# A change to a kernel

A Trainium2 kernel in raw Bass. Each change is traced through the code before it is run; then its result is given, and at the end why.

## The inputs

From the reference program:

~~~python
kernel_name = 'mk_conv_seq_d1_conv_nchw256_db4037'
_drawn_inputs = setup_inputs
def setup_inputs(seed: int = 0):
    np.random.seed(seed)
    _w = jnp.asarray
    def _rec_inputs():
        import jax
        import jax.numpy as jnp
        _gk = jax.random.key(seed)
        x = -7.109e-05 + 0.9999 * jax.random.normal(jax.random.fold_in(_gk, 1), (16, 256, 128, 128), jnp.float32)
        return x
    x = _rec_inputs()
    def _L0_conv_setup():
        import jax, jax.numpy as jnp
        import numpy as np
        EPS = 1e-12
        NUM_CLASSES = 80
        def _l2_normalize(x, axis):
            n = jnp.sqrt(jnp.sum(x * x, axis=axis, keepdims=True))
            return x / jnp.maximum(n, EPS)
        key = jax.random.key(seed)
        k1, k2, k3, k4 = jax.random.split(key, 4)
        B, C, H, W = (16, 256, 128, 128)
        N = NUM_CLASSES
        features = jax.random.normal(k1, (B, C, H, W), dtype=jnp.float32)
        centroids = jax.random.normal(k2, (N, C), dtype=jnp.float32)
        fc_w = jax.random.normal(k3, (C, C, 1, 1), dtype=jnp.float32) * 0.02
        fc_b = jax.random.normal(k4, (C,), dtype=jnp.float32) * 0.01
        return {'features': features, 'centroids': centroids, 'fc_w': fc_w, 'fc_b': fc_b}
    _L0_conv_all = _L0_conv_setup()
    _L0_conv_in = {k: v for k, v in _L0_conv_all.items() if k in ('centroids', 'fc_w', 'fc_b', )}
    del _L0_conv_all
    return {
        "x": x,
        "L0_conv_centroids": _L0_conv_in["centroids"],
        "L0_conv_fc_w": _L0_conv_in["fc_w"],
        "L0_conv_fc_b": _L0_conv_in["fc_b"],
    }
def setup_inputs(seed=0):
    import zlib
    import numpy as np
    out = dict(_drawn_inputs(seed))
    spreads = {}
    factors = {}
    for name, (base, spread) in spreads.items():
        noise = np.random.default_rng([zlib.crc32(name.encode()), seed]).standard_normal(out[name].shape)
        drawn = base * np.exp(spread * noise) if base else spread * noise
        out[name] = jnp.asarray(drawn.astype(out[name].dtype))
    for name, factor in factors.items():
        out[name] = (out[name] * factor).astype(out[name].dtype)
    return out
~~~

## The kernel

This version passes the check below.

~~~python
from contextlib import ExitStack
import concourse.bass as bass
from concourse import mybir
FP32 = mybir.dt.float32
FP32R = mybir.dt.float32r
BF16 = mybir.dt.bfloat16
I32 = mybir.dt.int32
U32 = mybir.dt.uint32
ALU = mybir.AluOpType
ACT = mybir.ActivationFunctionType
AX_X = mybir.AxisListType.X
EPS = 1e-12
def centre_smoothing_conv_kernel(nc, x, centroids, fc_w, fc_b, out):
    B, C, H, W = x.shape
    N = centroids.shape[0]
    O = fc_w.shape[0]
    P = 128
    KC = C // P
    OC = O // P
    PIX = 512
    T = PIX // P
    BLOCKS = H * W // PIX
    U = 4
    GROUPS = BLOCKS // U
    CX = C + 2
    TOTAL = B * BLOCKS
    GATHER = BLOCKS
    BLEND = BLOCKS + 2
    CONV = BLOCKS + 3
    STORE = BLOCKS + 4
    RING = BLOCKS + 4
    RING_GROUPS = RING // U
    x_v = x.rearrange("b (k p) h w -> b p k (h w)", p=P)
    out_v = out.rearrange("b (k p) h w -> b p k (h w)", p=P)
    table = nc.dram_tensor("centre_table", [N, C], FP32, kind="Internal").ap()
    ctx = ExitStack()
    with ctx:
        def sb(name, shape, dt=FP32):
            return ctx.enter_context(nc.sbuf_tensor(name, shape, dt))
        def pb(name, shape, dt=FP32):
            return ctx.enter_context(nc.psum_tensor(name, shape, dt))
        def sem(name):
            return ctx.enter_context(nc.semaphore(name))
        image = sb("image", [P, RING, T, C])
        index = sb("index", [P, RING, T], U32)
        stage = sb("stage", [P, 2, KC, PIX])
        x_hi = sb("x_hi", [P, T, CX], FP32R)
        x_lo = sb("x_lo", [P, T, C], FP32R)
        mask = sb("mask", [P, T, N], FP32R)
        tied = sb("tied", [P, T, N], BF16)
        rank = sb("rank", [P, T, N], BF16)
        order = sb("order", [P, T, N], BF16)
        best = sb("best", [P, T])
        best_rank = sb("best_rank", [P, T])
        rows = sb("rows", [P, U, T], U32)
        blend = sb("blend", [P, U, T, C])
        square = sb("square", [P, T, C], BF16)
        distance = sb("distance", [P, 2, T])
        alpha = sb("alpha", [P, 2, T])
        y_hi = sb("y_hi", [P, KC, PIX], FP32R)
        y_lo = sb("y_lo", [P, KC, PIX], FP32R)
        result = sb("result", [P, 2, OC, PIX])
        centre = sb("centre", [N, C])
        count = sb("count", [N, 2])
        class_t = sb("class_t", [P, KC, N])
        w_hi = sb("w_hi", [P, KC, O], FP32R)
        w_lo = sb("w_lo", [P, KC, O], FP32R)
        bias = sb("bias", [P, OC])
        ident = sb("ident", [P, P])
        norm = sb("norm", [N, 6])
        cent_in = blend[0:N, 0, 0, :]
        cent_sq = blend[0:N, 1, 0, :]
        w_in = blend[:, 2, 0:KC, :]
        order_i = blend[:, 3].rearrange("p t c -> p (t c)")[:, 0:T * N].bitcast(I32)
        xt_ps = pb("xt_ps", [P, T, C])
        yt_ps = pb("yt_ps", [P, KC, PIX])
        conv_ps = pb("conv_ps", [P, OC, PIX])
        sim_ps = pb("sim_ps", [P, T, N])
        sum_bank = pb("sum_bank", [P, PIX])
        sum_ps = sum_bank[0:N, 0:CX]
        s_const = sem("s_const")
        s_in = sem("s_in")
        s_setup_act = sem("s_setup_act")
        s_setup_dve = sem("s_setup_dve")
        s_setup_pe = sem("s_setup_pe")
        s_load = [sem(f"s_load{n}") for n in range(2)]
        s_gather = [sem(f"s_gather{n}") for n in range(U)]
        s_store = [sem(f"s_store{n}") for n in range(2)]
        s_table = sem("s_table")
        s_rows = [sem(f"s_rows{n}") for n in range(2)]
        s_sim = sem("s_sim")
        s_xt = sem("s_xt")
        s_best = sem("s_best")
        s_mask = sem("s_mask")
        s_index = sem("s_index")
        s_kept = sem("s_kept")
        s_hi = sem("s_hi")
        s_lo = sem("s_lo")
        s_sum = sem("s_sum")
        s_cchain = sem("s_cchain")
        s_centre = sem("s_centre")
        s_delta = sem("s_delta")
        s_dist = sem("s_dist")
        s_alpha = sem("s_alpha")
        s_y = sem("s_y")
        s_yt = sem("s_yt")
        s_y_hi = sem("s_y_hi")
        s_y_lo = sem("s_y_lo")
        s_conv = sem("s_conv")
        s_result = sem("s_result")
        block = ctx.enter_context(nc.Block())
        def done(n, each=1):
            return (n + 1) * each
        def landed(n):
            return (n + 1) * 16
        def behind(b, j, u, lag):
            least = lambda v, low: v if isinstance(v, int) else low
            return least(b, 2) * BLOCKS + least(j, 1) * U + u >= lag
        def live(b, j, u, lag):
            if not isinstance(b, int):
                return True
            if isinstance(j, int):
                return 0 <= b * BLOCKS + j * U + u - lag < TOTAL
            if b == 0:
                return lag < U
            return b < B or lag >= BLOCKS
        def schedule(eng, step):
            def group(b, j):
                for u in range(U):
                    step(b, j, u)
            def image_steps(b):
                group(b, 0)
                with eng.Fori(1, GROUPS) as j:
                    group(b, j)
            image_steps(0)
            image_steps(1)
            with eng.Fori(2, B) as b:
                image_steps(b)
            image_steps(B)
            group(B, GROUPS)
        def nth(b, j, u):
            return b * BLOCKS + j * U + u
        def ring_group(b, j, ahead=0):
            return (b * GROUPS + j + ahead) % RING_GROUPS
        def blend_place(b, j, u):
            return ring_group(b, j) * U + u + 2 if u < 2 else ring_group(b, j, 1) * U + u - 2
        @block.sync
        def _(sp):
            sp.dma_start(cent_in, centroids).then_inc(s_in, 16)
            sp.dma_start(w_in, fc_w.rearrange("(k p) c h w -> p k (c h w)", p=P)).then_inc(s_in, 16)
            sp.dma_start(bias[:, :], fc_b.rearrange("(k p) -> p k", p=P),
                         allow_slow_non_contiguous=True).then_inc(s_in, 16)
            def step(b, j, u):
                i = nth(b, j, u)
                if live(b, j, u, 0):
                    if behind(b, j, u, 2):
                        sp.wait_ge(s_xt, done(i - 2))
                    sp.dma_start(stage[:, u % 2], x_v[b, :, :, bass.ds((j * U + u) * PIX, PIX)]).then_inc(s_load[u % 2], 16)
                if live(b, j, u, STORE):
                    n = i - STORE
                    b2, j2 = (b - 2, GROUPS - 1) if isinstance(j, int) and j == 0 else (b - 1, j - 1)
                    sp.wait_ge(s_result, done(n, OC))
                    sp.dma_start(out_v[b2, :, :, bass.ds((j2 * U + u) * PIX, PIX)], result[:, u % 2]
                                 ).then_inc(s_store[u % 2], 16)
            schedule(sp, step)
            for slot in range(2):
                sp.wait_ge(s_store[slot], landed(TOTAL // 2 - 1))
        @block.gpsimd
        def _(pool):
            nc.gpsimd.memset(ident[:, :], 0.0).then_inc(s_const, 1)
            pool.wait_ge(s_const, 1)
            nc.gpsimd.affine_select(out=ident[:, :], in_=ident[:, :], compare_op=ALU.not_equal, fill=1.0, base=0,
                                    pattern=[[-1, P]], channel_multiplier=1).then_inc(s_const, 1)
            nc.gpsimd.iota(order_i, pattern=[[0, T], [-1, N]], base=N, channel_multiplier=0).then_inc(s_const, 1)
            pool.wait_ge(s_const, 3)
            nc.gpsimd.tensor_copy(order[:, :, :].rearrange("p t n -> p (t n)"), order_i).then_inc(s_const, 1)
            nc.gpsimd.memset(x_hi[:, :, C:CX].bitcast(FP32), 1.0).then_inc(s_const, 1)
            def step(b, j, u):
                if not live(b, j, u, GATHER):
                    return
                n = nth(b, j, u) - GATHER
                fresh = isinstance(j, int) and j == 0 and u == 0
                if behind(b, j, u, GATHER + U):
                    pool.wait_ge(s_gather[u], landed(T * (b * GROUPS + j - GROUPS) - 1))
                    pool.wait_ge(s_yt, done(n - U, KC))
                if fresh and behind(b, j, u, GATHER + 1):
                    pool.wait_ge(s_gather[U - 1], landed(T * GROUPS * (b - 1) - 1))
                pool.wait_ge(s_index, done(n))
                kept = index[:, bass.ds(ring_group(b, j, 1) * U + u, 1)].rearrange("p a t -> p (a t)")
                nc.gpsimd.tensor_copy(rows[:, u, 0:T // 2], kept[:, 0:T // 2]).then_inc(s_rows[0], 1)
                if fresh:
                    pool.wait_ge(s_const, 5)
                    pool.wait_ge(s_centre, b)
                    pool.dma_start(table, centre[:, :]).then_inc(s_table, 16)
                    pool.wait_ge(s_table, landed(b - 1))
                nc.gpsimd.tensor_copy(rows[:, u, T // 2:T], kept[:, T // 2:T]).then_inc(s_rows[1], 1)
                pool.wait_ge(s_const, 5)
                pool.wait_ge(s_rows[0], done(n))
                pool.wait_ge(s_rows[1], done(n))
                for t in range(T):
                    pool.indirect_dma_start(blend[:, u, t, :], None, table,
                                            bass.IndirectOffsetOnAxis(rows[:, u, t:t + 1], 0)
                                            ).then_inc(s_gather[u], 16)
            schedule(pool, step)
        @block.scalar
        def _(act):
            act.wait_ge(s_in, 48)
            nc.scalar.activation(cent_sq, cent_in, ACT.Square, accum_out=norm[:, 0:1]).then_inc(s_setup_act, 1)
            act.wait_ge(s_setup_act, 1)
            nc.scalar.activation(norm[:, 1:2], norm[:, 0:1], ACT.Sqrt).then_inc(s_setup_act, 1)
            nc.scalar.activation(norm[:, 4:5], norm[:, 0:1], ACT.Exp, scale=-1.0)
            for k in range(KC):
                act.wait_ge(s_setup_pe, k + 1)
                nc.scalar.activation(w_hi[:, k, :], conv_ps[:, k, 0:O], ACT.Copy).then_inc(s_setup_act, 1)
            def step(b, j, u):
                i = nth(b, j, u)
                if live(b, j, u, STORE):
                    n = i - STORE
                    if behind(b, j, u, STORE + 2):
                        act.wait_ge(s_store[u % 2], landed((b * GROUPS + j) * 2 + u // 2 - STORE // 2 - 1))
                    for o in range(OC):
                        act.wait_ge(s_conv, done(n, OC) - OC + o + 1)
                        nc.scalar.activation(result[:, u % 2, o], conv_ps[:, o], ACT.Relu,
                                             bias=bias[:, o:o + 1]).then_inc(s_result, 1)
                if live(b, j, u, CONV):
                    n = i - CONV
                    if behind(b, j, u, CONV + 1):
                        act.wait_ge(s_conv, done(n - 1, OC))
                    for k in range(KC):
                        act.wait_ge(s_yt, done(n, KC) - KC + k + 1)
                        nc.scalar.activation(y_hi[:, k], yt_ps[:, k], ACT.Copy).then_inc(s_y_hi, 1)
                if live(b, j, u, BLEND):
                    n = i - BLEND
                    act.wait_ge(s_delta, done(n))
                    for t in range(T):
                        nc.scalar.activation(square[:, t], blend[:, (u + 2) % U, t], ACT.Square,
                                             accum_out=distance[:, u % 2, t:t + 1]).then_inc(s_dist, 1)
                    act.wait_ge(s_dist, done(n, T))
                    if behind(b, j, u, BLEND + 2):
                        act.wait_ge(s_y, done(n - 2))
                    nc.scalar.activation(alpha[:, u % 2], distance[:, u % 2], ACT.Exp, scale=-1.0 / C).then_inc(s_alpha, 1)
                if live(b, j, u, 0):
                    act.wait_ge(s_xt, done(i))
                    if behind(b, j, u, RING):
                        act.wait_ge(s_y, done(i - RING))
                    nc.scalar.activation(image[:, bass.ds(ring_group(b, j) * U + u, 1)].rearrange("p a t c -> p (a t) c"),
                                         xt_ps[:, :, :], ACT.Copy).then_inc(s_kept, 1)
                    if behind(b, j, u, 1):
                        act.wait_ge(s_sum, done(i - 1))
                    nc.scalar.activation(x_hi[:, :, 0:C], xt_ps[:, :, :], ACT.Copy).then_inc(s_hi, 1)
            schedule(act, step)
        @block.vector
        def _(dve):
            squared, root, r, s = (norm[:, n:n + 1] for n in range(4))
            steps = [0]
            def then(ins):
                steps[0] += 1
                ins.then_inc(s_setup_dve, 1)
                dve.wait_ge(s_setup_dve, steps[0])
            dve.wait_ge(s_setup_act, 2)
            then(nc.vector.tensor_scalar(root, root, EPS, None, ALU.max))
            then(nc.vector.reciprocal(r, root))
            then(nc.vector.tensor_tensor(s, squared, r, ALU.mult))
            then(nc.vector.tensor_tensor(s, s, root, ALU.add))
            then(nc.vector.tensor_scalar(s, s, 0.5, EPS, ALU.mult, ALU.max))
            then(nc.vector.reciprocal(r, s))
            then(nc.vector.tensor_scalar(cent_sq, cent_in, r, None, ALU.mult))
            dve.wait_ge(s_setup_pe, KC + 1)
            then(nc.vector.tensor_copy(class_t[:, :, :], sim_ps[:, 0:KC, :]))
            for k in range(KC):
                dve.wait_ge(s_setup_act, 3 + k)
                then(nc.vector.tensor_tensor(w_lo[:, k, :], conv_ps[:, k, 0:O], w_hi[:, k, :].bitcast(FP32),
                                             ALU.subtract))
            dve.wait_ge(s_const, 5)
            def per_class(v):
                return v.unsqueeze(2).to_broadcast([P, T, N])
            def blended(b, j, u):
                return image[:, bass.ds(blend_place(b, j, u), 1)].rearrange("p a t c -> p (a t) c")
            def step(b, j, u):
                i = nth(b, j, u)
                if live(b, j, u, 1):
                    dve.wait_ge(s_hi, done(i - 1))
                    if behind(b, j, u, 2):
                        dve.wait_ge(s_sum, done(i - 2))
                    nc.vector.tensor_tensor(x_lo[:, :, :], xt_ps[:, :, :], x_hi[:, :, 0:C].bitcast(FP32),
                                            ALU.subtract).then_inc(s_lo, 1)
                if live(b, j, u, BLEND):
                    n = i - BLEND
                    slot = (u + 2) % U
                    dve.wait_ge(s_gather[slot], landed(T * ((b * GROUPS + j) - RING_GROUPS + (u + 2) // U + 1) - 1))
                    dve.wait_ge(s_kept, done(n))
                    nc.vector.tensor_tensor(blend[:, slot], blend[:, slot], blended(b, j, u), ALU.subtract).then_inc(s_delta, 1)
                if live(b, j, u, CONV):
                    n = i - CONV
                    if behind(b, j, u, CONV + 1):
                        dve.wait_ge(s_conv, done(n - 1, OC))
                    for k in range(KC):
                        dve.wait_ge(s_y_hi, done(n, KC) - KC + k + 1)
                        nc.vector.tensor_tensor(y_lo[:, k], yt_ps[:, k], y_hi[:, k].bitcast(FP32),
                                                ALU.subtract).then_inc(s_y_lo, 1)
                if isinstance(j, int) and j == 0 and u == 0 and live(b, j, u, 1):
                    dve.wait_ge(s_sum, done(i - 1))
                    nc.vector.tensor_scalar(count[:, 0:1], sum_ps[:, C:C + 1], 1.0, None, ALU.max).then_inc(s_cchain, 1)
                    dve.wait_ge(s_cchain, b * 2 - 1)
                    nc.vector.reciprocal(count[:, 1:2], count[:, 0:1]).then_inc(s_cchain, 1)
                    dve.wait_ge(s_cchain, b * 2)
                    if behind(b, j, u, BLOCKS + 1):
                        dve.wait_ge(s_table, landed(b - 2))
                    nc.vector.tensor_scalar(centre[:, :], sum_ps[:, 0:C], count[:, 1:2], None, ALU.mult).then_inc(s_centre, 1)
                if live(b, j, u, 0):
                    dve.wait_ge(s_sim, done(i))
                    nc.vector.reduce_max(best[:, :], sim_ps[:, :, :], AX_X).then_inc(s_best, 1)
                    dve.wait_ge(s_best, done(i, 4) - 3)
                    nc.vector.tensor_tensor(tied[:, :, :], sim_ps[:, :, :], per_class(best[:, :]), ALU.is_equal).then_inc(s_best, 1)
                    dve.wait_ge(s_best, done(i, 4) - 2)
                    nc.vector.tensor_tensor(rank[:, :, :], tied[:, :, :], order[:, :, :], ALU.mult).then_inc(s_best, 1)
                    dve.wait_ge(s_best, done(i, 4) - 1)
                    nc.vector.reduce_max(best_rank[:, :], rank[:, :, :], AX_X).then_inc(s_best, 1)
                    dve.wait_ge(s_best, done(i, 4))
                    if behind(b, j, u, 1):
                        dve.wait_ge(s_sum, done(i - 1))
                    nc.vector.tensor_tensor(mask[:, :, :], order[:, :, :], per_class(best_rank[:, :]), ALU.is_equal).then_inc(s_mask, 1)
                    if behind(b, j, u, RING):
                        dve.wait_ge(s_rows[1], done(i - RING))
                    nc.vector.tensor_scalar(index[:, bass.ds(ring_group(b, j) * U + u, 1)].rearrange("p a t -> p (a t)"),
                                            best_rank[:, :], -1.0, float(N), ALU.mult, ALU.add).then_inc(s_index, 1)
                if live(b, j, u, BLEND):
                    n = i - BLEND
                    slot = (u + 2) % U
                    dve.wait_ge(s_alpha, done(n))
                    place = blended(b, j, u)
                    for t in range(T):
                        last = nc.vector.scalar_tensor_tensor(blend[:, slot, t], blend[:, slot, t], alpha[:, u % 2, t:t + 1],
                                                              place[:, t], ALU.mult, ALU.add)
                    last.then_inc(s_y, 1)
            schedule(dve, step)
        @block.tensor
        def _(pe):
            pe.wait_ge(s_in, 48)
            pe.wait_ge(s_const, 5)
            for k in range(KC):
                for o in range(OC):
                    last = nc.tensor.transpose(conv_ps[:, k, o * P:(o + 1) * P], w_in[:, o, k * P:(k + 1) * P], ident[:, :])
                last.then_inc(s_setup_pe, 1)
            pe.wait_ge(s_setup_dve, 7)
            for k in range(KC):
                last = nc.tensor.transpose(sim_ps[:, k, :], cent_sq[:, k * P:(k + 1) * P], ident[0:N, 0:N])
            last.then_inc(s_setup_pe, 1)
            pe.wait_ge(s_setup_act, 4)
            pe.wait_ge(s_setup_dve, 10)
            def add_to_sums(n, first):
                pe.wait_ge(s_mask, done(n))
                pe.wait_ge(s_lo, done(n))
                for t in range(T):
                    nc.tensor.matmul(sum_ps, mask[:, t, :], x_hi[:, t, :], start=(first and t == 0), stop=False,
                                     skip_group_check=True)
                    last = nc.tensor.matmul(sum_ps[:, 0:C], mask[:, t, :], x_lo[:, t, :], start=False, stop=False,
                                            skip_group_check=True)
                last.then_inc(s_sum, 1)
            def step(b, j, u):
                i = nth(b, j, u)
                if live(b, j, u, CONV):
                    n = i - CONV
                    pe.wait_ge(s_y, done(n))
                    if behind(b, j, u, CONV + 1):
                        pe.wait_ge(s_y_lo, done(n - 1, KC))
                    for k in range(KC):
                        for t in range(T):
                            last = nc.tensor.transpose(yt_ps[:, k, t * P:(t + 1) * P], blend[:, (u + 1) % U, t, k * P:(k + 1) * P],
                                                       ident[:, :])
                        last.then_inc(s_yt, 1)
                if live(b, j, u, 0):
                    pe.wait_ge(s_load[u % 2], landed((b * GROUPS + j) * 2 + u // 2))
                    if behind(b, j, u, 1):
                        pe.wait_ge(s_best, done(i - 1, 4) - 2)
                    for t in range(T):
                        for k in range(KC):
                            last = nc.tensor.matmul(sim_ps[:, t, :], stage[:, u % 2, k, t * P:(t + 1) * P], class_t[:, k, :],
                                                    start=(k == 0), stop=(k == KC - 1))
                    last.then_inc(s_sim, 1)
                if live(b, j, u, 1):
                    first = isinstance(j, int) and j == 0 and u == 1
                    if first and behind(b, j, u, BLOCKS):
                        pe.wait_ge(s_centre, b)
                    add_to_sums(i - 1, first)
                if live(b, j, u, 0):
                    if behind(b, j, u, 1):
                        pe.wait_ge(s_lo, done(i - 1))
                    for t in range(T):
                        for k in range(KC):
                            last = nc.tensor.transpose(xt_ps[:, t, k * P:(k + 1) * P], stage[:, u % 2, k, t * P:(t + 1) * P],
                                                       ident[:, :])
                    last.then_inc(s_xt, 1)
                if live(b, j, u, CONV):
                    n = i - CONV
                    if behind(b, j, u, CONV + 1):
                        pe.wait_ge(s_result, done(n - 1, OC))
                    for k in range(KC):
                        pe.wait_ge(s_y_hi, done(n, KC) - KC + k + 1)
                        for o in range(OC):
                            for w in (w_hi, w_lo):
                                nc.tensor.matmul(conv_ps[:, o], w[:, k, o * P:(o + 1) * P], y_hi[:, k],
                                                 start=(k == 0 and w is w_hi), stop=False)
                    for k in range(KC):
                        pe.wait_ge(s_y_lo, done(n, KC) - KC + k + 1)
                        for o in range(OC):
                            last = nc.tensor.matmul(conv_ps[:, o], w_hi[:, k, o * P:(o + 1) * P], y_lo[:, k],
                                                    start=False, stop=(k == KC - 1))
                            if k == KC - 1:
                                last.then_inc(s_conv, 1)
            schedule(pe, step)
_INS = ["x", "L0_conv_centroids", "L0_conv_fc_w", "L0_conv_fc_b"]
def kernel(**inputs):
    import numpy as _np
    import concourse.bacc as _bacc
    from concourse import mybir as _mybir
    from concourse.bass_utils import run_bass_kernel_spmd as _run
    nc = _bacc.Bacc("TRN2", target_bir_lowering=False, num_devices=1)
    arrays, args = {}, []
    for name in _INS:
        a = _np.ascontiguousarray(inputs[name])
        arrays[f"in_{name}_dram"] = a
        args.append(nc.dram_tensor(f"in_{name}_dram", a.shape, _mybir.dt.from_np(a.dtype), kind="ExternalInput").ap())
    shape = inputs["x"].shape
    out_shape = (shape[0], inputs["L0_conv_fc_w"].shape[0], shape[2], shape[3])
    args.append(nc.dram_tensor("out_0_dram", out_shape, _mybir.dt.float32, kind="ExternalOutput").ap())
    centre_smoothing_conv_kernel(nc, *args)
    r = _run(nc, [arrays], core_ids=[0])
    return r.results[0]["out_0_dram"]
~~~

## The check

Each version is built for the chip and then run in the instruction-level simulator with its race detector on. The run must end, and the outputs must be finite and agree with the reference within bounds. A version can fail by a data race, a semaphore race, a deadlock, NaN or inf, wrong values, a read of memory that it has not written, or a refusal by the build. The simulator fills memory that was never written with NaN and refuses most reads of bytes that still belong to an earlier tile.

## Change 1, to the kernel above

~~~diff
--- before.py
+++ after.py
@@ -24,6 +24,7 @@
     GROUPS = BLOCKS // U
     CX = C + 2
     TOTAL = B * BLOCKS
+    ROWS = BLOCKS - 1
     GATHER = BLOCKS
     BLEND = BLOCKS + 2
     CONV = BLOCKS + 3
@@ -83,11 +84,11 @@
         s_setup_act = sem("s_setup_act")
         s_setup_dve = sem("s_setup_dve")
         s_setup_pe = sem("s_setup_pe")
-        s_load = [sem(f"s_load{n}") for n in range(2)]
+        s_load = [sem(f"s_load{n}") for n in range(U)]
         s_gather = [sem(f"s_gather{n}") for n in range(U)]
         s_store = [sem(f"s_store{n}") for n in range(2)]
         s_table = sem("s_table")
-        s_rows = [sem(f"s_rows{n}") for n in range(2)]
+        s_rows = sem("s_rows")
         s_sim = sem("s_sim")
         s_xt = sem("s_xt")
         s_best = sem("s_best")
@@ -140,10 +141,30 @@
             group(B, GROUPS)
         def nth(b, j, u):
             return b * BLOCKS + j * U + u
+        def alone(b, j, u):
+            return live(b, j, u, 0) and not live(b, j, u, CONV)
+        def first_image(b):
+            return isinstance(b, int) and b == 0
+        def stage_of(b, u):
+            if first_image(b) and u >= 2:
+                return blend[:, u].rearrange("p t c -> p (t c)").rearrange("p (k n) -> p k n", k=KC)
+            return stage[:, u % 2]
+        def xt_of(b, j, u):
+            if alone(b, j, u) and u % 2:
+                return yt_ps[:, :, :].rearrange("p k n -> p (k n)").rearrange("p (t c) -> p t c", t=T)
+            return xt_ps[:, :, :]
+        def before(b, j, u):
+            if u:
+                return b, j, u - 1
+            if isinstance(j, int) and j == 0:
+                return (b - 1 if isinstance(b, int) else b), GROUPS - 1, U - 1
+            return b, (j - 1 if isinstance(j, int) else j), U - 1
         def ring_group(b, j, ahead=0):
             return (b * GROUPS + j + ahead) % RING_GROUPS
         def blend_place(b, j, u):
             return ring_group(b, j) * U + u + 2 if u < 2 else ring_group(b, j, 1) * U + u - 2
+        def rows_place(b, j, u):
+            return ring_group(b, j, 1) * U + u + 1 if u + 1 < U else ring_group(b, j, 2) * U
         @block.sync
         def _(sp):
             sp.dma_start(cent_in, centroids).then_inc(s_in, 16)
@@ -153,9 +174,13 @@
             def step(b, j, u):
                 i = nth(b, j, u)
                 if live(b, j, u, 0):
-                    if behind(b, j, u, 2):
-                        sp.wait_ge(s_xt, done(i - 2))
-                    sp.dma_start(stage[:, u % 2], x_v[b, :, :, bass.ds((j * U + u) * PIX, PIX)]).then_inc(s_load[u % 2], 16)
+                    lag = U if first_image(b) else 2
+                    if behind(b, j, u, lag):
+                        sp.wait_ge(s_xt, done(i - lag))
+                    elif u >= 2:
+                        sp.wait_ge(s_const, 5)
+                        sp.wait_ge(s_setup_pe, KC)
+                    sp.dma_start(stage_of(b, u), x_v[b, :, :, bass.ds((j * U + u) * PIX, PIX)]).then_inc(s_load[u], 16)
                 if live(b, j, u, STORE):
                     n = i - STORE
                     b2, j2 = (b - 2, GROUPS - 1) if isinstance(j, int) and j == 0 else (b - 1, j - 1)
@@ -176,31 +201,41 @@
             nc.gpsimd.tensor_copy(order[:, :, :].rearrange("p t n -> p (t n)"), order_i).then_inc(s_const, 1)
             nc.gpsimd.memset(x_hi[:, :, C:CX].bitcast(FP32), 1.0).then_inc(s_const, 1)
             def step(b, j, u):
-                if not live(b, j, u, GATHER):
-                    return
-                n = nth(b, j, u) - GATHER
-                fresh = isinstance(j, int) and j == 0 and u == 0
-                if behind(b, j, u, GATHER + U):
-                    pool.wait_ge(s_gather[u], landed(T * (b * GROUPS + j - GROUPS) - 1))
-                    pool.wait_ge(s_yt, done(n - U, KC))
-                if fresh and behind(b, j, u, GATHER + 1):
-                    pool.wait_ge(s_gather[U - 1], landed(T * GROUPS * (b - 1) - 1))
-                pool.wait_ge(s_index, done(n))
-                kept = index[:, bass.ds(ring_group(b, j, 1) * U + u, 1)].rearrange("p a t -> p (a t)")
-                nc.gpsimd.tensor_copy(rows[:, u, 0:T // 2], kept[:, 0:T // 2]).then_inc(s_rows[0], 1)
-                if fresh:
+                i = nth(b, j, u)
+                n = i - GATHER
+                gathers = live(b, j, u, GATHER)
+                fresh = isinstance(j, int) and j == 0 and u == 0 and gathers
+                ahead = (u + 1) % U
+                if gathers:
+                    pool.wait_ge(s_rows, done(n, 2))
+                    if behind(b, j, u, GATHER + U):
+                        pool.wait_ge(s_yt, done(n - U, KC))
+                    elif u >= 2:
+                        pool.wait_ge(s_xt, done(BLOCKS - U + u))
+                    if fresh:
+                        if behind(b, j, u, GATHER + 1):
+                            pool.wait_ge(s_gather[U - 1], landed(T * GROUPS * (b - 1) - 1))
+                        pool.wait_ge(s_centre, b)
+                if live(b, j, u, ROWS):
+                    if behind(b, j, u, ROWS + U):
+                        pool.wait_ge(s_gather[ahead], landed(T * ((b * GROUPS + j) - GROUPS + (u + 1) // U) - 1))
+                    else:
+                        pool.wait_ge(s_index, done(i - ROWS))
+                    kept = index[:, bass.ds(rows_place(b, j, u), 1)].rearrange("p a t -> p (a t)")
+                    if fresh:
+                        nc.gpsimd.tensor_copy(rows[:, ahead, 0:T // 2], kept[:, 0:T // 2]).then_inc(s_rows, 1)
+                        pool.wait_ge(s_const, 5)
+                        pool.dma_start(table, centre[:, :]).then_inc(s_table, 16)
+                        pool.wait_ge(s_table, landed(b - 1))
+                        nc.gpsimd.tensor_copy(rows[:, ahead, T // 2:T], kept[:, T // 2:T]).then_inc(s_rows, 1)
+                    else:
+                        nc.gpsimd.tensor_copy(rows[:, ahead, :], kept).then_inc(s_rows, 2)
+                if gathers:
                     pool.wait_ge(s_const, 5)
-                    pool.wait_ge(s_centre, b)
-                    pool.dma_start(table, centre[:, :]).then_inc(s_table, 16)
-                    pool.wait_ge(s_table, landed(b - 1))
-                nc.gpsimd.tensor_copy(rows[:, u, T // 2:T], kept[:, T // 2:T]).then_inc(s_rows[1], 1)
-                pool.wait_ge(s_const, 5)
-                pool.wait_ge(s_rows[0], done(n))
-                pool.wait_ge(s_rows[1], done(n))
-                for t in range(T):
-                    pool.indirect_dma_start(blend[:, u, t, :], None, table,
-                                            bass.IndirectOffsetOnAxis(rows[:, u, t:t + 1], 0)
-                                            ).then_inc(s_gather[u], 16)
+                    for t in range(T):
+                        pool.indirect_dma_start(blend[:, u, t, :], None, table,
+                                                bass.IndirectOffsetOnAxis(rows[:, u, t:t + 1], 0)
+                                                ).then_inc(s_gather[u], 16)
             schedule(pool, step)
         @block.scalar
         def _(act):
@@ -244,10 +279,10 @@
                     if behind(b, j, u, RING):
                         act.wait_ge(s_y, done(i - RING))
                     nc.scalar.activation(image[:, bass.ds(ring_group(b, j) * U + u, 1)].rearrange("p a t c -> p (a t) c"),
-                                         xt_ps[:, :, :], ACT.Copy).then_inc(s_kept, 1)
+                                         xt_of(b, j, u), ACT.Copy).then_inc(s_kept, 1)
                     if behind(b, j, u, 1):
                         act.wait_ge(s_sum, done(i - 1))
-                    nc.scalar.activation(x_hi[:, :, 0:C], xt_ps[:, :, :], ACT.Copy).then_inc(s_hi, 1)
+                    nc.scalar.activation(x_hi[:, :, 0:C], xt_of(b, j, u), ACT.Copy).then_inc(s_hi, 1)
             schedule(act, step)
         @block.vector
         def _(dve):
@@ -282,7 +317,7 @@
                     dve.wait_ge(s_hi, done(i - 1))
                     if behind(b, j, u, 2):
                         dve.wait_ge(s_sum, done(i - 2))
-                    nc.vector.tensor_tensor(x_lo[:, :, :], xt_ps[:, :, :], x_hi[:, :, 0:C].bitcast(FP32),
+                    nc.vector.tensor_tensor(x_lo[:, :, :], xt_of(*before(b, j, u)), x_hi[:, :, 0:C].bitcast(FP32),
                                             ALU.subtract).then_inc(s_lo, 1)
                 if live(b, j, u, BLEND):
                     n = i - BLEND
@@ -321,7 +356,7 @@
                         dve.wait_ge(s_sum, done(i - 1))
                     nc.vector.tensor_tensor(mask[:, :, :], order[:, :, :], per_class(best_rank[:, :]), ALU.is_equal).then_inc(s_mask, 1)
                     if behind(b, j, u, RING):
-                        dve.wait_ge(s_rows[1], done(i - RING))
+                        dve.wait_ge(s_rows, done(i - RING, 2))
                     nc.vector.tensor_scalar(index[:, bass.ds(ring_group(b, j) * U + u, 1)].rearrange("p a t -> p (a t)"),
                                             best_rank[:, :], -1.0, float(N), ALU.mult, ALU.add).then_inc(s_index, 1)
                 if live(b, j, u, BLEND):
@@ -364,18 +399,20 @@
                     pe.wait_ge(s_y, done(n))
                     if behind(b, j, u, CONV + 1):
                         pe.wait_ge(s_y_lo, done(n - 1, KC))
+                    else:
+                        pe.wait_ge(s_lo, done(i - 2))
                     for k in range(KC):
                         for t in range(T):
                             last = nc.tensor.transpose(yt_ps[:, k, t * P:(t + 1) * P], blend[:, (u + 1) % U, t, k * P:(k + 1) * P],
                                                        ident[:, :])
                         last.then_inc(s_yt, 1)
                 if live(b, j, u, 0):
-                    pe.wait_ge(s_load[u % 2], landed((b * GROUPS + j) * 2 + u // 2))
+                    pe.wait_ge(s_load[u], landed(b * GROUPS + j))
                     if behind(b, j, u, 1):
                         pe.wait_ge(s_best, done(i - 1, 4) - 2)
                     for t in range(T):
                         for k in range(KC):
-                            last = nc.tensor.matmul(sim_ps[:, t, :], stage[:, u % 2, k, t * P:(t + 1) * P], class_t[:, k, :],
+                            last = nc.tensor.matmul(sim_ps[:, t, :], stage_of(b, u)[:, k, t * P:(t + 1) * P], class_t[:, k, :],
                                                     start=(k == 0), stop=(k == KC - 1))
                     last.then_inc(s_sim, 1)
                 if live(b, j, u, 1):
@@ -384,11 +421,12 @@
                         pe.wait_ge(s_centre, b)
                     add_to_sums(i - 1, first)
                 if live(b, j, u, 0):
-                    if behind(b, j, u, 1):
-                        pe.wait_ge(s_lo, done(i - 1))
+                    lag = 2 if alone(b, j, u) else 1
+                    if behind(b, j, u, lag):
+                        pe.wait_ge(s_lo, done(i - lag))
                     for t in range(T):
                         for k in range(KC):
-                            last = nc.tensor.transpose(xt_ps[:, t, k * P:(k + 1) * P], stage[:, u % 2, k, t * P:(t + 1) * P],
+                            last = nc.tensor.transpose(xt_of(b, j, u)[:, t, k * P:(k + 1) * P], stage_of(b, u)[:, k, t * P:(t + 1) * P],
                                                        ident[:, :])
                     last.then_inc(s_xt, 1)
                 if live(b, j, u, CONV):
~~~

### Trace

1. Hunks in order.
 - `ROWS = BLOCKS - 1`. `s_load` grows from 2 to 4 semaphores; the two `s_rows` become one.
 - New helpers: `alone`, `first_image`, `stage_of` (image 0, u≥2 uses `blend[:, u]`), `xt_of` (odd blocks with no CONV use `yt_ps`), `before`, `rows_place`.
 - SP: load lag 4 in image 0, and slots 2 and 3 wait on setup.
 - Pool: row copies run one block ahead, with changed waits.
 - ACT and DVE: operands go through `xt_of`; the index wait uses `s_rows` with 2 per block.
 - PE: an added `s_lo` wait before the first `yt_ps` transpose, `s_load[u]`, and lag 2 for lone blocks.

2. Constants: BLOCKS=32, U=4, GROUPS=8, GATHER=32, BLEND=34, CONV=35, RING=36, RING_GROUPS=9, TOTAL=512. `behind` uses least(b,2), least(j,1).

3. `alone(b,j,u)` is live at 0 and not live at CONV. For b=0, j=0: i-35<0, so alone. For b=0, j symbolic: `live(...,35)` returns `lag < U`, false, so alone. For b=1, j=0: 32+u-35≥0 only at u=3, so u=0..2 are alone. For b=1, j symbolic: b<B, live, so not alone. Block 33 is therefore the last to use `yt_ps`; block 34 (u=2) uses `xt_ps`; block 35 starts CONV.

4. `xt_ps` is [P,4,256] fp32, 4 KiB or two banks; `yt_ps` is [P,2,512], also 4 KiB. The rearrange of (k n) to (t c) puts t,k·128 within a 256-column run. PSUM totals 2+2+2+1+1=8 banks (`sim_ps` is 4·80·4=1280 B). Nothing grows.

5. Lone-block buffers: PE transposes block i into xt_of(i) after `s_lo ≥ done(i-2)`. Block i-2 used the same buffer, and its DVE subtract read it. ACT reads of i-2: x_hi's copy (`s_hi`) precedes s_lo of i-2, and the image copy precedes that on ACT's in-order queue. Is the ordering proved for the detector? DVE waits `s_hi`, which increments on ACT completion, and ACT is strict FIFO. Closed by `dve.wait_ge(s_hi, done(i - 1))`. Block 34 (u=2, b=1) has alone true and lag 2: buffer `xt_ps`, last used by 32. Fine. Block 35 has lag 1: `s_lo ≥ 35`, covering 34 in `xt_ps`. Fine.

6. Does `behind(b,j,u,2)` fire correctly? At b=0, j=0, u=0,1 it is false; u=2 true. With j symbolic, least=1·4+u≥2, true.

7. `yt_ps` at block 35: PE waits `s_y ≥ 1`, then the else branch: i-2=33, `s_lo ≥ 34`, so block 33's subtract is done. In the step, add_to_sums(34) comes later; s_lo(33) is produced by DVE step 34, already past. No cycle. `behind(1,0,3,36)`: 32+0+3=35≥36 false, so else; at j=1 symbolic, 32+4≥36 true. Good.

8. `before`: at DVE step b=0, j=0, u=1 gives (0,0,0), xt. At symbolic j in image 0, u=0 gives (0,j,3): j is an expression, presumably not an int, thus alone true and odd, `yt_ps`. Block 4j-1 is odd; right. b=1, j=0, u=0: returns (0,7,3): live 0 (31<512), CONV 28+3-35<0, alone, u odd: yt. Right. b=1, j=0, u=1..3: (1,0,0..2): u=1 gives yt (block 33) at step u=2; block 34 xt. Symbolic j in image 1, u=0: (1,j,3) not alone, xt; block 35 is xt. Right. b symbolic, j=0: (b,7,3): b non-int gives live True for both; not alone. For b=16, j=0, u=0: (15,7,3): 511 live, 476 live; xt. Right.

9. x_lo reuse: unchanged. x_hi also: ACT writes x_hi for block i after `s_sum ≥ i`, and s_sum(i-1) follows s_lo(i-1). Fine. PE step i now: sim, sums(i-1), then transpose i with wait s_lo(i-2). In step order, add_to_sums(i-1) precedes the transpose of i and already waits `s_lo, done(n)` with n=i-1. So the lag gives little here and no new hazard in order on PE.

10. Loads into `blend[:,2]` and `[:,3]` in image 0. blend[:,2] holds `w_in` in its first KC rows of T; SP waits `s_setup_pe ≥ 2` (weight transposes done). Slot 3 holds `order_i`; `s_const ≥ 5`, with gpsimd's copy at 4 and memset at 5. Is 5 a proof that increment 4 finished? Five increments of one each are needed, so yes. `cent_in` and `cent_sq` are in blend 0 and 1, untouched. View: blend[:,u] is 4·256=1024 floats, k=2 by n=512: matches `stage[:, u%2]`. The elif applies only where `behind` is false: b=0, j=0, u=2,3. Deadlock? PE setup needs `s_in` only, no load. s_setup_pe's k=0,1 increments come first. Fine.

11. Does SP's `b` at image 0 being int hold for other images? stage_of for b≥1 uses stage[u%2] with lag 2: block 32 uses stage[0] after s_xt(30). Block 30 lived in blend[2], the last user of stage[0] being block 28; fine. Block 34: stage[0] after s_xt(32). s_load[u] per slot: each image contributes 8 per u, target landed(b·8+j). PE reads at that wait. In-flight loads on one semaphore: block i+4's load is issued after s_xt(i), which follows PE's wait; for lag 2 after s_xt(i+2). One in flight per semaphore.

12. DMA into blend versus gathers: gather of n=2 (block 34, u=2) into blend[:,2] must follow the readers of block 30 in blend[2]: `pool.wait_ge(s_xt, done(BLOCKS - U + u))` gives done(30). Sim and transposes of block 30 precede s_xt on PE in order. For u=3: done(31). For u<2, gathers write blend[0],[1], holding cent_in/cent_sq. Readers: ACT's Square, PE transposes and DVE are ordered by s_centre(1). `pool.wait_ge(s_centre, b)` at fresh, b=1. Fine. The elif applies at `behind(1,0,u,36)` false: 32+u<36 for all u=0..3. Good.

13. Row copies: live(b,j,u,31). First at i=31: b=0, j symbolic, u=3: live returns `lag < U` when b==0 and j is not int: 31<4 false! So block 31's row copy (n=0) is not made there. Then the first row copy is at i=32, copying n=1 into ahead=1. But `pool.wait_ge(s_rows, done(0,2))` = 2 stands at i=32 before it.

14. Is i=31 reachable with int j? `group(b, 0)` is j=0; `eng.Fori(1, GROUPS) as j` covers j=1..7 with a symbolic j. A `with` body is issued once with a loop variable, and the code's own `isinstance(j, int)` tests depend on that. So at b=0, j=7, u=3 `live` takes the line `if b == 0: return lag < U` and gives 31 < 4, false. The Pool step at block 31 emits neither a copy nor a gather. All of b=0, j=0 has i-31<0, also not live. Image 0 emits no row copy at all.

15. Could another place supply block 0's rows? The only `s_rows` increments are inside `if live(b, j, u, ROWS)` on Pool. DVE only waits on it. The Pool prologue increments `s_const` only. At b=1, j=0, u=0: n=0, `gathers` is true (32-32=0), and the first line emitted is `pool.wait_ge(s_rows, done(n, 2))`, that is s_rows ≥ 2. The copy in that step is below the wait on the same queue and serves n=1 (`rows_place`: ring_group(1,0,1)=(8+1)%9=0, place 1). The semaphore is 0. Pool waits for ever.

16. Consequences: no gather is issued, `s_gather[0]` stays 0, so DVE at block 34 waits for landed(T·((8)-9+0+1)-1)... with u=2, (u+2)//4=1, T·1-1=3, hence 64, and blocks. `s_y` stays 0, PE at block 35 blocks on it, nothing is stored, and SP's store wait never ends.

17. The tail shows the same mismatch. At b=16 with symbolic j, `b < B or lag >= BLOCKS` is false for 31, so copies for late blocks are missing too, while gathers with lag 32 remain live. `group(16,0)` copies n=481..484 only.

18. The remaining Pool waits, briefly: the dropped `s_gather[u]` wait is replaced by `s_gather[ahead]` before the rows overwrite; `s_index` for later blocks is dropped where `behind(...,35)` holds, which rests on DVE's earlier progress through gathers (DVE's s_y for n-3 sits in a much later step). In the step that gathers n, the prior gather's landing does not itself order index n+1, which is copied there, but from n=4 on s_yt for n-4 follows the s_y of that block, from a DVE step after index n+1. None of these is reached.

19. Weighing: blocks 0 to 31 are ordered by steps 5 to 11. At block 32 Pool meets a wait that no instruction can satisfy, on every schedule. The forecast is a deadlock, with the missing copy at block 31 as its cause.

Verdict before the run: it deadlocks (chance of passing: 4 in 100).

### Result

The version deadlocked.

~~~text
DeadlockException: Deadlock detected!
simulate(): machine quiescent with 17 timeline(s) still parked — deadlock:
  Core 0: PL waits for an instruction of its own.
  The program has branches, so an instruction said to be still to come may never run.
  Core 0: PL is stuck at I-524 (EventSemaphore, just before kernel.py:226): s_rows (Sem116) is 0 and must be >= 2. PL I-525 (TensorCopy, kernel.py:226) would add 1, but comes 1 instruction after this wait, on the same engine; 22 more instructions would add to it.
  Co
~~~

## Trying a fix

Steps 13 to 15 found this fault: I-524 is the `s_rows` wait for `done(0, 2)`, and I-525 is the copy for block 1. Step 17 has its twin in the tail. A repair must give block 31 a literal `j` and make tail copies live; the message is cut.

~~~diff
--- before.py
+++ after.py
@@ -125,5 +125,5 @@
             if b == 0:
                 return lag < U
-            return b < B or lag >= BLOCKS
+            return b < B or lag >= ROWS
         def schedule(eng, step):
             def group(b, j):
@@ -132,6 +132,7 @@
             def image_steps(b):
                 group(b, 0)
-                with eng.Fori(1, GROUPS) as j:
+                with eng.Fori(1, GROUPS - 1) as j:
                     group(b, j)
+                group(b, GROUPS - 1)
             image_steps(0)
             image_steps(1)
~~~

With group 7 peeled, `live` is exact there: block 31 copies row 0 and step 543 copies none. Tail groups 1 to 6 reach at most block 508, so all 512 copies exist. Tests for `j == 0` are unaffected, and ring places keep their values. The risk is a hidden race in the dropped `s_index` wait or the table write; `s_xt`, `s_yt`, `s_centre` and the fresh step's `s_gather[U - 1]` wait appear to order both, so a pass is likely. Chance of passing: 85 in 100.

The patched version passed the check.

The run confirms that row copies now exist for both ends and that the reuse of `blend` and `yt_ps` passes in the simulator; the patched version was not run on a chip. The patch cures the fault and keeps the copies one block ahead. It gives up a shorter program: every image now emits a third group. The tail line was not tested alone. The try says that a repair must give block 31 a literal `j`; that is one way and not the only one, since block 0's row copy could also be written out on its own on Pool before the first gathering step.

## Why change 1 failed

A queue cannot pass a wait whose only increments come later on it. The rule comes from the code and the message. Before the change each gathering step copied its own rows ahead of its waits on them. A chip would hang too (not run): the Trainium skill's page on debugging hangs names unsatisfiable semaphore waits as a usual cause.

The trace in hindsight. The forecast was right, by the real cause; steps 13 to 15 decided it. Two slips did not change the outcome. Step 10 says PE setup needs `s_in` only; before its first transposes PE also waits for `s_const` 5, which Pool's setup raises without any load. Step 16 prints "T·((8)-9+0+1)-1"; the code gives 8-9+1+1 = 1, as the same line then uses.

Step 17's second fault is real in the code, but the failing run never reached it. The patched version removes it with `lag >= ROWS` and the separate last group. It leaves the `blend` and `yt_ps` reuse of steps 5 to 12 unaltered, and the simulator accepted it.

To carry over. When work is moved one step ahead under a liveness helper written for particular lags, evaluate that helper at the new lag for the first and last blocks with a loop variable. Then check that the producer of item 0 is issued before the first wait on it.
